# A change to a kernel

A Trainium2 kernel in raw Bass. Each change is traced through the code before it is run; then its result is given, and at the end why.

## The inputs

From the reference program:

~~~python
kernel_name = 'mk_early_fusion_d1_tok_img1024_r4_c33859'
~~~

The reference program's inputs, by name, type and shape:

~~~text
x: float32 [8, 64, 256, 4]
txt: float32 [8, 128, 256]
L0_tok_Wq_w: float32 [64, 64]
L0_tok_Wq_b: float32 [64]
L0_tok_Wk_w: float32 [64, 64]
L0_tok_Wk_b: float32 [64]
L0_tok_Wv_w: float32 [64, 64]
L0_tok_Wv_b: float32 [64]
L0_tok_w_bias: float32 [256, 256]
L0_tok_out_w: float32 [256, 256]
L0_tok_out_b: float32 [256]
L0_tok_ln_g: float32 [256]
L0_tok_ln_b: float32 [256]
L0_tok_local_mask: bool [256, 256]
L0_attn_W_in: float32 [256, 1024]
L0_attn_conv_w: float32 [512, 4]
L0_attn_conv_b: float32 [512]
L0_attn_W_x: float32 [512, 48]
L0_attn_W_dt: float32 [16, 512]
L0_attn_b_dt: float32 [512]
L0_attn_A_log: float32 [512, 16]
L0_attn_D: float32 [512]
L0_attn_W_out: float32 [512, 256]
L0_attn_gamma: float32 [256]
L0_attn_beta: float32 [256]
L0_ffn_norm_w: float32 [256]
L0_ffn_w_macro: float32 [4, 256]
L0_ffn_w_micro: float32 [4, 2, 256]
L0_ffn_w1: float32 [8, 512, 256]
L0_ffn_w2: float32 [8, 256, 512]
~~~

## The kernel

This version passes the check below. Parts that the changes do not touch are left out, as marked.

~~~python
from contextlib import ExitStack
import concourse.bass as bass
from concourse import mybir
F32 = mybir.dt.float32
BF16 = mybir.dt.bfloat16
F16 = mybir.dt.float16
I32 = mybir.dt.int32
ACT = mybir.ActivationFunctionType
ALU = mybir.AluOpType
AX = mybir.AxisListType.X
P = 128
B, F, L, H = 8, 64, 256, 4
LT = 128
D = H * F
T = L + LT
TB = T // P
LB = L // P
KB = D // P
DIN = 2 * D
M = DIN // P
S = 16
R = D // 16
TAPS = 4
G, EPG = 4, 2
E = G * EPG
FF = 512
FB = FF // P
LOOPS = 2
NX = LOOPS * E
LOG = G + E
W_TOP = 2.0 ** 14
LN_EPS, RMS_EPS, TOP_EPS = 1e-5, 1e-6, 1e-9
ROWS = ("out_b", "ln_g", "ln_b", "gamma", "beta")
C_CONV, C_CONVB, C_BDT, C_D, C_A = 0, TAPS, TAPS + 1, TAPS + 2, TAPS + 3
CH = TAPS + 3 + S
BESIDE = [
# ... lines 37 to 44 left out
BETWEEN = 6
RING = 4
HALVES = 2
HM = M // HALVES
ON_POOL = tuple(range(S))
def schedule(mamba, experts):
    beside = [(at, name, k) for at, name, k in BESIDE if mamba]
    steps = [("load", 0)] if mamba else []
    def piece(name):
        return [(name, BETWEEN)] if mamba else []
    if not experts:
        order = [(name, k) for _, name, k in beside]
        for before, maxima in (("mix", 2), ("mix_out", 3), ("widen_x", 3)):
            for _ in range(maxima):
                order.insert(order.index((before, 0)), ("w1_max", sum(name == "w1_max" for name, _ in order)))
        order.insert(order.index(("widen_x", 0)), ("w1_scale", 0))
        at = order.index(("widen_z", 0)) + 1
        order[at:at] = [("widen_z", m) for m in range(1, M)]
        for e in range(E):
            order.insert(order.index(("decay", 2 * e)) + 1, ("w1_split", e))
        steps += order
    else:
        steps += [("logits", 0), ("shift", 0)] + [beside.pop(0)[1:] for _ in range(2 * mamba)]
        units = [("weigh", 0)]
        for n in range(1, NX + 1):
            ups = [("up", n, 0), ("up", n, 1)] if n < NX else []
            downs = [("down", n - 1, 0), ("down", n - 1, 1)]
            if n == E:
                gate = [("widen_z", m) for m in range(1, M)] if mamba else []
                units += downs + piece("scan_in") + [("square", 1)] + gate[:2] + [("route", 1)] + piece("scan_run")
                units += [("low", 1)] + gate[2:] + piece("scan_out") + ups[:1] + [("logits", 1), ("shift", 1)] + ups[1:]
                units += [("weigh", 1)]
            elif n == 3:
                units += ups + downs
            else:
                for j in range(2):
                    units += ups[j:j + 1] + downs[j:j + 1]
        units.append(("store", 0))
        done = 0
        for unit in units:
            while unit[0] in ("up", "down") and beside and beside[0][0] <= done:
                steps.append(beside.pop(0)[1:])
            steps.append(unit)
            done += unit[0] in ("up", "down")
        steps += [one[1:] for one in beside]
    steps = [one if len(one) == 2 else (one[0], one[1:]) for one in steps]
    if mamba:
        steps += [("up", (NX, 0)), ("up", (NX, 1)), ("handover", 0)]
    placed = []
    for name, k in steps:
        placed.append((name, k))
        if name == "scan" and (k != BETWEEN or not experts):
            placed += [("scan_in", k), ("scan_run", k), ("scan_out", k)]
            if k < S - 1:
                placed.append(("sum_y", k))
        if name == "scan_out":
            placed.append(("sum_y", k))
    return placed
def fusion_kernel(nc, x, txt, w_qkv, w_bias_t, mask_t, out_w, rows, w_in, chan, w_x, w_dt, w_out,
                  w_route, norm_w, w1, w2, ident, pick, lower, rows_c, out):
    with ExitStack() as ctx:
        def sb(name, shape, dt=F32):
            return ctx.enter_context(nc.sbuf_tensor(name, shape, dt))
        def pb(name, shape):
            return ctx.enter_context(nc.psum_tensor(name, shape, F32))
        sems = {}
        def sem(name):
            sems[name] = ctx.enter_context(nc.semaphore(name))
            return sems[name]
        W1 = sb("W1", [P, 2, E, KB, FF], F16)
        W2 = sb("W2", [P, E, FB, D])
        WIN = sb("WIN", [P, KB, 2 * DIN])
        WX = sb("WX", [P, M, P])
        WDT = sb("WDT", [R, DIN])
        WOUT = sb("WOUT", [P, M, D])
        OW = sb("OW", [P, KB, D])
        WQ = sb("WQ", [F + 1, 4 * F])
        EWT = sb("EWT", [P, LB, L])
        ROW = sb("ROW", [P, len(ROWS), D])
        CHAN = sb("CHAN", [P, M, CH])
        WRF = sb("WRF", [P, KB, LOG])
        WR = sb("WR", [P, 2, KB, LOG], F16)
        NW = sb("NW", [P, KB])
        WMAX = sb("WMAX", [P, E + 1, KB])
        TOPW = sb("TOPW", [P, 4])
        WSCALE = sb("WSCALE", [P, KB])
        UNSCALE = sb("UNSCALE", [P, 1])
        IDENT = sb("IDENT", [P, P])
        PICKF = sb("PICKF", [P, 2 * S])
        PICK = sb("PICK", [P, 2 * S], BF16)
        LOWER = sb("LOWER", [P, TB, G * G])
        HALF = sb("HALF", [P, TB])
        X = sb("X", [F + 1, H, L])
        YTT = sb("YTT", [P, KB, L])
# ... lines 139 to 141 left out
        STAT = sb("STAT", [P, TB, 6])
        MV = sb("MV", [P, TB, 2])
        VE = sb("VE", [P, TB])
        RSTD = sb("RSTD", [P, TB])
        U = sb("U", [P, M, T])
        SZ = sb("SZ", [P, M, T])
        DT = sb("DT", [64, T])
        BC3 = sb("BC3", [P, T], BF16)
        DEL = sb("DEL", [P, M, T])
        DU = sb("DU", [P, M, T])
        Y = sb("Y", [P, M, T])
        DA = sb("DA", [P, 2, M, T])
        CB = sb("CB", [P, RING, T])
        HS = sb("HS", [P, M, T])
        HC = sb("HC", [P, 2, M, T])
        XB, EX, CONV = DU, HS, HS
        OPE, LNO = HC[:, 0], HC[:, 1]
        scratch = HC[:, :, :, :].rearrange("p a m t -> p (a m t)")
        EK = scratch[:, 0:1024].rearrange("p (b n) -> p b n", b=LB)
        SG = scratch[:, 1024:1536].rearrange("p (b n) -> p b n", b=LB)
        RES = scratch[:, 1536:2048].rearrange("p (b n) -> p b n", b=LB)
        YT = scratch[:, 2048:2560].rearrange("p (b n) -> p b n", b=LB)
        DD = scratch[:, 2560:3072].rearrange("p (b n) -> p b n", b=LB)
        REST = scratch[:, 2048:2048 + T]
        HI = scratch[:, 2560:2560 + T // 2].bitcast(BF16)
        MASK = scratch[:, 0:LB * L].bitcast(I32).rearrange("p (b n) -> p b n", b=LB)
        H2 = sb("H2", [P, TB, D])
        Z = sb("Z", [P, TB, D])
        ZN = sb("ZN", [P, TB, D])
        OUT = scratch[:, 0:TB * D].rearrange("p (b n) -> p b n", b=TB)
        ZNT = sb("ZNT", [P, LOOPS, 2, KB, T], F16)
        HH = sb("HH", [P, 2, FB, T])
        STAGE = HH[:, :, :, :].rearrange("p a f t -> p (a f t)").rearrange("p (s k n) -> p s k n", s=3, k=KB)
        SS = sb("SS", [P, TB])
        SSE = sb("SSE", [P, TB])
        RMS = sb("RMS", [P, TB])
        LG = sb("LG", [P, TB, LOG])
        PR = sb("PR", [P, TB, LOG])
        MX = sb("MX", [P, TB, 1 + G])
        SM = sb("SM", [P, TB, 1 + G])
        RK = sb("RK", [P, 2, TB, G * G])
        RANK = sb("RANK", [P, TB, G])
        TOP = sb("TOP", [P, 5, TB, G])
        TS = sb("TS", [P, 2, TB])
        YS = sb("YS", [P, TB, D])
        COMB = sb("COMB", [P, LOOPS, TB, E])
        HP = pb("HP", [P, 2, 512])
        YP = pb("YP", [P, 2, 512])
        MP = pb("MP", [P, 4, 512])
        DB = MP[:, 0:2, :].rearrange("p b n -> p (b n)")[:, 0:HM * T]
        def states(k):
            return (HS[:, :, :], HC[:, 0], HC[:, 1])[k % 3]
        def y_out(tb):
            return YP[:, tb // 2, (tb % 2) * D:(tb % 2 + 1) * D]
        BANKS = (3, 0, 1, 3)
        GATE_BANK = (MP[:, 1, 0:T], HP[:, 0, 0:T], HP[:, 1, 0:T], YP[:, 0, 0:T])
        ZTP = (MP[:, 2:4], HP)
        LGP = YP[:, 1, D:D + TB * LOG]
        weights_in = ctx.enter_context(nc.semaphore("weights_in"))
        early_in = ctx.enter_context(nc.semaphore("early_in"))
        prepared_late = ctx.enter_context(nc.semaphore("prepared_late"))
        w2_in = ctx.enter_context(nc.semaphore("w2_in"))
        v_prep = ctx.enter_context(nc.semaphore("v_prep"))
        prepared = ctx.enter_context(nc.semaphore("prepared"))
        prep_chain = ctx.enter_context(nc.semaphore("prep_chain"))
        arrived = ctx.enter_context(nc.semaphore("arrived"))
        go = ctx.enter_context(nc.semaphore("go"))
        sp_seen = ctx.enter_context(nc.semaphore("sp_seen"))
        x_in = sem("x_in")
        txt_in = sem("txt_in")
        v_chain = sem("v_chain")
# ... lines 213 to 260 left out
        ms_made = [sem(f"ms_made{j}") for j in range(LOOPS)]
        rms_made = [sem(f"rms_made{j}") for j in range(LOOPS)]
        zn_made = [sem(f"zn_made{j}") for j in range(LOOPS)]
        zn_turned = [sem(f"zn_turned{j}") for j in range(LOOPS)]
        znt_high = [sem(f"znt_high{j}") for j in range(LOOPS)]
        znt_low = [sem(f"znt_low{j}") for j in range(LOOPS)]
        logits_done = [sem(f"logits_done{j}") for j in range(LOOPS)]
        lg_shifted = [sem(f"lg_shifted{j}") for j in range(LOOPS)]
        lg_exped = [sem(f"lg_exped{j}") for j in range(LOOPS)]
        weighed = [sem(f"weighed{j}") for j in range(LOOPS)]
        squares = sem("squares")
        z_made = sem("z_made")
        w1_in = [sem(f"w1_in{j}") for j in range(3)]
        w1_maxed = sem("w1_maxed")
        top_in, top_out = sem("top_in"), sem("top_out")
        w1_scaled = sem("w1_scaled")
        w1_timed = sem("w1_timed")
        w1_high, w1_low = sem("w1_high"), sem("w1_low")
        hidden = sem("hidden")
        silued = sem("silued")
        y_done = sem("y_done")
        y_scaled = sem("y_scaled")
        y_added = sem("y_added")
        out_made = sem("out_made")
        stored = sem("stored")
        first, last = min(s.num for s in sems.values()), max(s.num for s in sems.values())
        assert last - first + 1 == len(sems)
        def run(eng, emit, meet):
            emit(eng, 0, True, False)
            meet(eng, 0)
            with eng.Fori(1, B) as i:
                emit(eng, i, True, True)
                meet(eng, i)
            emit(eng, B, False, True)
        def meet(eng, i):
            eng.drain().then_inc(arrived, 1)
            eng.wait_ge(go, i + 1)
        EARLY = [(EWT[:, :, :], w_bias_t), (X[0:F, :, :], x[0]), (WQ[:, :], w_qkv), (ROW[:, :, :], rows)]
        LATER = [(IDENT[:, :], ident), (OW[:, :, :], out_w), (WIN[:, :, :], w_in), (CHAN[:, :, :], chan),
                 (WX[:, :, :], w_x), (WDT[:, :], w_dt), (PICKF[:, :], pick), (WRF[:, :, :], w_route),
                 (NW[:, :], norm_w), (WOUT[:, :, :], w_out), (LOWER[:, :, :], lower)]
        def weights_ready(eng):
            eng.wait_ge(weights_in, 16 * len(LATER))
        block = ctx.enter_context(nc.Block())
        @block.sync
        def _(sp):
# ... lines 307 to 311 left out
            def emit(eng, i, mamba, experts):
                for stage, _k in schedule(mamba, experts):
                    if stage == "load":
                        ti = txt[i] if isinstance(i, int) else txt[bass.ds(i, 1), :, :].rearrange("a t d -> (a t) d")
                        eng.dma_start(H1[:, LB, :], ti).then_inc(txt_in, 16)
                    if stage == "turn_mixed":
                        eng.wait_ge(proj_done, LB)
                        xi = x[i + 1] if isinstance(i, int) else \
                            x[bass.ds(i + 1, 1), :, :, :].rearrange("a c h l -> (a c) h l")
                        eng.dma_start(X[0:F, :, :], xi).then_inc(x_in, 16)
                    if stage in ("w1_max", "w1_split"):
                        n = _k + (E if stage == "w1_split" else 0)
                        if 3 <= n < E + 3:
                            eng.wait_ge(w1_maxed, n - 2)
# ... lines 326 to 332 left out
                    if stage == "delta":
                        for n in range(RING):
                            eng.dma_start(CB[:, n, :], rows_c[S + n:S + n + 1, :].to_broadcast([P, T])).then_inc(c_in[n], 16)
                    if stage == "scan" and 1 <= _k <= S - RING:
                        n = _k + RING - 1
                        eng.wait_ge(hc_made, _k)
                        eng.dma_start(CB[:, n % RING, :], rows_c[S + n:S + n + 1, :].to_broadcast([P, T]))\
                            .then_inc(c_in[n % RING], 16)
                    if stage == "mamba_out" and not experts:
                        eng.dma_start(W2[:, :, :, :], w2).then_inc(w2_in, 16)
                        eng.wait_ge(w2_in, 16)
                    if stage == "handover":
                        eng.wait_ge(x_in, 16)
                    if stage == "store":
                        eng.wait_ge(out_made, 1)
                        if isinstance(i, int):
                            oi = out[i - 1].rearrange("(b p) d -> p b d", p=P)
                        else:
                            oi = out[bass.ds(i - 1, 1), :, :].rearrange("a (b p) d -> p (a b) d", p=P)
                        eng.dma_start(oi, OUT[:, :, :]).then_inc(stored, 16)
                        eng.wait_ge(stored, 16)
            def meet_sp(eng, i):
                turn = i + 1 if isinstance(i, int) else eng.snap(i + 1)
                eng.sem_inc(arrived, 1)
                eng.wait_ge(go, turn)
                eng.sem_inc(sp_seen, 1)
            run(sp, emit, meet_sp)
        @block.tensor
        def _(pe):
            pe.wait_ge(prepared, 2)
            def stay_warm(bank, n):
                for _ in range(n):
                    nc.tensor.matmul(bank, W1[:, 0, 0, 0, 0:P], ZNT[:, 0, 0, 0, :], start=True, stop=True)
            pe.wait_ge(early_in, 16 * (len(EARLY) + 1))
            def emit(pe, i, mamba, experts):
                ahead = 1 if experts else NX
                def mix_matmul(out_, lhsT, rhs, k, n):
                    return nc.tensor.matmul(out_, lhsT, rhs, start=(k == 0), stop=(k == n - 1))
                def second_layer(n, half):
                    if n:
                        pe.wait_ge(silued, FB * (n + 1 - ahead))
                    if n % E:
                        pe.wait_ge(y_scaled, TB * (n - 1 - n // E) + min(2 * half + 2, TB))
                    if n == E:
                        pe.wait_ge(y_added, TB * n)
                        if mamba:
                            pe.wait_ge(sz_made, M)
                    if n % E == 0 and half:
                        pe.wait_ge(lg_shifted[n // E], 2)
                    for tb in range(2 * half, min(2 * half + 2, TB)):
                        for fb in range(FB):
                            mm = mix_matmul(y_out(tb), HH[:, n % 2, fb, tb * P:(tb + 1) * P], W2[:, n % E, fb, :], fb, FB)
                    mm.then_inc(y_done, 1)
                for stage, k in schedule(mamba, experts):
                    if stage == "project":
                        for h in range(H):
                            mm = mix_matmul(MP[:, 2 * k + h // 2, (h % 2) * D:(h % 2 + 1) * D],
                                            X[:, h, k * P:(k + 1) * P], WQ[:, :], 0, 1)
                        mm.then_inc(proj_done, 1)
                    elif stage == "mix":
                        pe.wait_ge(kv_made, LB)
                        pe.wait_ge(res_made, LB)
                        pe.wait_ge(q_exped, LB)
                        for tb in range(LB):
                            for s in range(LB):
                                mm = mix_matmul(MP[:, tb, :], EWT[:, s, tb * P:(tb + 1) * P], EK[:, s, :], s, LB)
# ... lines 399 to 439 left out
                    elif stage == "widen_z":
                        if k == 0:
                            pe.wait_ge(xb_made, 3)
                        elif experts and k < 3:
                            pe.wait_ge(silued, FB * (E - ahead))
                        elif experts:
                            pe.wait_ge(y_added, TB * E)
                        for kb in range(KB):
                            mm = mix_matmul(GATE_BANK[k], WIN[:, kb, (M + k) * P:(M + k + 1) * P], X2T[:, kb, :], kb, KB)
# ... lines 449 to 467 left out
                    elif stage == "route":
                        if k:
                            pe.wait_ge(silued, FB * (E - ahead))
                            if mamba:
                                pe.wait_ge(sz_made, 3)
                            else:
                                stay_warm(HP[:, 0, 0:T], 20)
                        for tb in range(TB):
# ... lines 476 to 480 left out
                        if k and not mamba:
                            pe.wait_ge(y_added, TB * E)
                            stay_warm(YP[:, 0, 0:T], 12)
                    elif stage == "logits":
                        if k:
                            pe.wait_ge(y_added, TB * E)
                            pe.wait_ge(znt_low[k], 1)
                        for tb in range(TB):
# ... lines 489 to 493 left out
                        mm.then_inc(logits_done[k], 1)
                    elif stage == "up":
                        n, half = k
                        if half == 0 and n % E == 0:
                            pe.wait_ge(znt_low[n // E % LOOPS], 1)
                        for fb in (2 * half, 2 * half + 1):
                            before = FB * (n - ahead) + fb - 2
                            if before >= 0 and (n % E or half):
                                pe.wait_ge(silued, before + 1)
                            for kb in range(KB):
# ... lines 504 to 506 left out
                            mm.then_inc(hidden, 1)
                    elif stage == "down":
                        second_layer(*k)
            def meet_pe(pe, i):
                pe.drain().then_inc(arrived, 1)
                stay_warm(MP[:, 3, 0:T], 13)
                pe.wait_ge(go, i + 1)
            run(pe, emit, meet_pe)
        @block.scalar
        def _(act):
# ... lines 517 to 519 left out
            def prepare_late():
                act.wait_ge(weights_in, 16 * len(LATER))
                nc.scalar.activation(CHAN[:, :, C_A:], CHAN[:, :, C_A:], ACT.Exp).then_inc(prep_chain, 1)
                act.wait_ge(prep_chain, 2)
                nc.scalar.mul(CHAN[:, :, C_A:], CHAN[:, :, C_A:], -1.0).then_inc(prepared_late, 1)
                weights_ready(act)
            def emit(act, i, mamba, experts):
                ahead = 1 if experts else NX
                for stage, k in schedule(mamba, experts):
                    if stage == "project":
# ... lines 530 to 533 left out
                        nc.scalar.activation(SG[:, k, :].rearrange("p (h n) -> p h n", h=H), pj[:, :, 0:F],
                                             ACT.Exp, scale=-1.0).then_inc(q_exped, 1)
                    elif stage == "turn_mixed":
                        if not experts:
                            prepare_late()
                        act.wait_ge(yt_turned, 1)
                        nc.scalar.activation(YTT[:, :, :].rearrange("p k t -> p (k t)"), MP[:, 2, :],
                                             ACT.Copy).then_inc(ytt_copied, 1)
                    elif stage == "turn_x2":
                        act.wait_ge(x2_turned, 1)
                        nc.scalar.activation(X2T[:, :, :], MP[:, 0:KB, 0:T], ACT.Copy).then_inc(x2t_copied, 1)
                    elif stage == "widen_x":
                        act.wait_ge(widened, k + 1)
                        nc.scalar.activation(CONV[:, k, :], MP[:, (k + 2) % 4, 0:T], ACT.Identity,
                                             bias=CHAN[:, k, C_CONVB:C_CONVB + 1],
                                             scale=CHAN[:, k, TAPS - 1:TAPS]).then_inc(tap_made, 1)
                    elif stage == "u":
                        act.wait_ge(conv_done, k + 1)
# ... lines 552 to 555 left out
                    elif stage == "states_in":
                        act.wait_ge(dbc_done, 1)
                        nc.scalar.activation(DT[:, :], MP[0:64, 2, 0:T], ACT.Copy).then_inc(dt_copied, 1)
                    elif stage == "delta":
                        for m in range(M):
# ... lines 561 to 565 left out
                        act.wait_ge(abs_made, M)
                        nc.scalar.activation(EX[:, :, :], EX[:, :, :], ACT.Exp, scale=-1.0).then_inc(ex_made, 1)
                    elif stage == "ln":
                        act.wait_ge(ope_made, 1)
                        nc.scalar.activation(LNO, OPE, ACT.Ln).then_inc(ln_made, 1)
                    elif stage == "decay":
                        if k == 0:
                            act.wait_ge(del_made, 1)
                            if not experts:
                                act.wait_ge(prepared_late, 2)
                        for kk in (k, k + 1):
                            if kk >= 2:
                                act.wait_ge(scanned, HALVES * (kk - 1))
                            for m in range(M):
                                ins = nc.scalar.activation(DA[:, kk % 2, m, 1:], DEL[:, m, 1:], ACT.Exp,
                                                           scale=CHAN[:, m, C_A + kk:C_A + kk + 1])
                            ins.then_inc(da_made, 1)
                    elif stage == "square" and k:
                        for tb in range(TB):
                            act.wait_ge(y_added, TB * (E - 1) + tb + 1)
                            nc.scalar.activation(ZN[:, tb, :], Z[:, tb, :], ACT.Square,
                                                 accum_out=SS[:, tb:tb + 1]).then_inc(squares, 1)
                    elif stage == "low":
                        act.wait_ge(zn_turned[k], 1)
                        nc.scalar.activation(ZNT[:, k, 0], ZTP[k][:, :, 0:T], ACT.Copy).then_inc(znt_high[k], 1)
                    elif stage == "shift":
                        act.wait_ge(lg_shifted[k], 2)
                        nc.scalar.activation(PR[:, :, :], LG[:, :, :], ACT.Exp).then_inc(lg_exped[k], 1)
                    elif stage == "down" and k[0] % E < E - 1:
                        n, half = k
                        for tb in range(2 * half, min(2 * half + 2, TB)):
                            act.wait_ge(y_done, 2 * n + half + 1)
                            if n:
                                act.wait_ge(y_added, TB * (n - 1) + tb + 1)
                            if n % E == 0 and tb == 0:
                                act.wait_ge(weighed[n // E], 1)
                            nc.scalar.activation(YS[:, tb, :], y_out(tb), ACT.Copy,
                                                 scale=COMB[:, n // E, tb, n % E:n % E + 1]).then_inc(y_scaled, 1)
                    elif stage == "up":
                        n, half = k
                        if half == 0:
                            if experts and n >= 2:
                                act.wait_ge(y_done, 2 * (n - 1))
                            if not experts:
                                act.wait_ge(w1_low, E)
                        for fb in (2 * half, 2 * half + 1):
                            act.wait_ge(hidden, FB * (n - ahead) + fb + 1)
                            nc.scalar.activation(HH[:, n % 2, fb, :], HP[:, fb % 2, 0:T], ACT.Silu,
                                                 scale=UNSCALE[:, 0:1]).then_inc(silued, 1)
                    elif stage == "w1_split":
                        act.wait_ge(w1_scaled, 1)
                        act.wait_ge(w1_in[(E + k) % 3], 16 * ((E + k) // 3 + 1))
                        slot = STAGE[:, (E + k) % 3]
                        for kb in range(KB):
                            nc.scalar.activation(slot[:, kb, :], slot[:, kb, :], ACT.Copy,
                                                 scale=WSCALE[:, kb:kb + 1]).then_inc(w1_timed, 1)
                        act.wait_ge(w1_timed, KB * (k + 1))
                        nc.scalar.activation(W1[:, 0, k], slot, ACT.Copy).then_inc(w1_high, 1)
                    elif stage == "handover":
                        act.wait_ge(z_made, 1)
                        if experts:
                            act.wait_ge(out_made, 1)
                        nc.scalar.activation(H2[:, :, :], H1[:, :, :], ACT.Copy).then_inc(h2_copied, 1)
            run(act, emit, meet)
        @block.vector
        def _(dve):
# ... lines 632 to 641 left out
            def emit(dve, i, mamba, experts):
                count = [0]
                def link(ins):
                    count[0] += 1
                    ins.then_inc(v_chain, 1)
                    dve.wait_ge(v_chain, count[0])
                def variance(src, var):
                    for tb in range(TB if src is not None else 0):
                        ins = v.bn_stats(STAT[:, tb, :], src[:, tb, :])
                        if tb < TB - 1:
                            ins.then_inc(v_chain, 1)
                            count[0] += 1
                    link(ins)
                    for tb in range(TB):
                        ins = v.bn_aggr(MV[:, tb, :], STAT[:, tb, :])
                        if tb < TB - 1:
                            ins.then_inc(v_chain, 1)
                            count[0] += 1
                    link(ins)
                    v.tensor_scalar(VE[:, :], MV[:, :, 1], LN_EPS, None, ALU.add).then_inc(var, 1)
                def normalise(dst, src, blocks, rstd):
                    dve.wait_ge(rstd, 1)
                    for tb in range(blocks):
                        ins = v.tensor_scalar(dst[:, tb, :], src[:, tb, :], MV[:, tb, 0:1], RSTD[:, tb:tb + 1],
                                              ALU.subtract, ALU.mult)
                        if tb < blocks - 1:
                            ins.then_inc(v_chain, 1)
                            count[0] += 1
                    return ins
                def add_expert(n, half):
                    for tb in range(2 * half, min(2 * half + 2, TB)):
                        dve.wait_ge(y_done, 2 * n + half + 1)
                        dve.wait_ge(y_added, TB * n)
                        v.scalar_tensor_tensor(out=Z[:, tb, :], in0=y_out(tb), scalar=COMB[:, n // E, tb, n % E:n % E + 1],
                                               in1=Z[:, tb, :], op0=ALU.mult, op1=ALU.add).then_inc(y_added, 1)
                def wide(ap):
                    return ap.rearrange("p m t -> p (m t)")
                def into_states(k, half):
                    n = HALVES * k + half
                    if n:
                        dve.wait_ge(scanned, n)
                    own = slice(HM * half, HM * (half + 1))
                    v.tensor_tensor(DB.rearrange("p (m t) -> p m t", m=HM), DU[:, own, :],
                                    MP[:, 2 + k % 2, 0:T].unsqueeze(1).to_broadcast([P, HM, T]), ALU.mult).then_inc(db_made, 1)
                for stage, k in schedule(mamba, experts):
                    if stage == "project":
                        pj = MP[:, 2 * k:2 * k + 2, :].rearrange("p b (h n) -> p (b h) n", n=D)
                        dve.wait_ge(k_exped, k + 1)
                        dve.wait_ge(q_exped, k + 1)
                        v.tensor_tensor(EK[:, k, 0:D].rearrange("p (h n) -> p h n", h=H),
                                        EK[:, k, D:].rearrange("p (h n) -> p h n", h=H),
                                        pj[:, :, 2 * F:3 * F], ALU.mult).then_inc(kv_made, 1)
                        v.tensor_tensor(RES[:, k, :].rearrange("p (h n) -> p h n", h=H),
                                        ROW[:, 0, :].rearrange("p (h n) -> p h n", h=H),
                                        pj[:, :, 3 * F:4 * F], ALU.add).then_inc(res_made, 1)
                    elif stage == "mix":
                        dve.wait_ge(q_exped, LB)
                        dve.wait_ge(mixed, LB)
                        link(v.scalar_tensor_tensor(out=DD[:, :, :], in0=SG[:, :, :], scalar=1.0,
                                                    in1=MP[:, 0:LB, D:], op0=ALU.add, op1=ALU.mult))
                        link(v.reciprocal(DD[:, :, :], DD[:, :, :]))
                        v.tensor_tensor(YT[:, :, :], DD[:, :, :], MP[:, 0:LB, 0:D], ALU.mult).then_inc(yt_made, 1)
                    elif stage == "turn_mixed" and not experts:
                        dve.wait_ge(weights_in, 16 * len(LATER))
                        v.tensor_copy(PICK[:, :], PICKF[:, :]).then_inc(prepared_late, 1)
                        weights_ready(dve)
                    elif stage == "mix_out":
                        dve.wait_ge(out_projected, 1)
                        dve.wait_ge(res_made, LB)
                        link(v.tensor_tensor(H1[:, 0:LB, :], RES[:, :, :],
                                             MP[:, 3, :].rearrange("p (b n) -> p b n", b=LB), ALU.add))
                        dve.wait_ge(txt_in, 16)
                        variance(H1, var1)
# ... lines 715 to 718 left out
                    elif stage == "widen_x":
                        dve.wait_ge(tap_made, k + 1)
                        xin = MP[:, (k + 2) % 4, 0:T]
                        for j in range(1, TAPS):
                            ins = v.scalar_tensor_tensor(out=CONV[:, k, j:], in0=xin[:, 0:T - j],
                                                         scalar=CHAN[:, k, TAPS - 1 - j:TAPS - j],
                                                         in1=CONV[:, k, j:], op0=ALU.mult, op1=ALU.add)
                            if j < TAPS - 1:
                                link(ins)
                            else:
                                ins.then_inc(conv_done, 1)
                    elif stage == "states_in":
# ... lines 731 to 744 left out
                    elif stage == "delta":
                        for m in range(M):
                            dve.wait_ge(abs_made, m + 1)
                            v.tensor_scalar(XB[:, m, :], MP[:, BANKS[m], 0:T], CHAN[:, m, C_BDT:C_BDT + 1], None,
                                            ALU.add).then_inc(xb_made, 1)
                        dve.wait_ge(xb_made, M)
                        dve.wait_ge(ex_made, 1)
                        v.tensor_scalar(OPE, EX[:, :, :], 1.0, None, ALU.add).then_inc(ope_made, 1)
                        dve.wait_ge(ope_made, 1)
                        link(v.scalar_tensor_tensor(out=wide(EX[:, :, :]), in0=wide(OPE), scalar=-1.0, in1=wide(EX[:, :, :]),
                                                    op0=ALU.add, op1=ALU.subtract))
                        link(v.scalar_tensor_tensor(out=wide(EX[:, :, :]), in0=wide(XB[:, :, :]), scalar=0.0,
                                                    in1=wide(EX[:, :, :]), op0=ALU.max, op1=ALU.subtract))
                        dve.wait_ge(ln_made, 1)
                        v.tensor_tensor(DEL[:, :, :], LNO, EX[:, :, :], ALU.add).then_inc(del_made, 1)
                        dve.wait_ge(del_made, 1)
                        dve.wait_ge(u_made, M)
# ... lines 762 to 767 left out
                    elif stage == "scan_run":
                        dve.wait_ge(da_made, k + 1)
                        if k >= 3:
                            dve.wait_ge(y_summed, k - 2)
                        for half in range(HALVES):
                            if half:
                                into_states(k, half)
                            dve.wait_ge(db_made, HALVES * k + half + 1)
                            own = slice(HM * half, HM * (half + 1))
                            v.tensor_tensor_scan(wide(states(k)[:, own, :]), wide(DA[:, k % 2, own]), DB, 0.0,
                                                 ALU.mult, ALU.add).then_inc(scanned, 1)
                    elif stage == "scan_out" and k not in ON_POOL:
                        dve.wait_ge(c_in[k % RING], 16 * (k // RING + 1))
                        dve.wait_ge(scanned, HALVES * (k + 1))
# ... lines 782 to 785 left out
                    elif stage == "mamba_out":
# ... lines 787 to 806 left out
                        link(v.tensor_tensor(SSE[:, :], SSE[:, :], RSTD[:, :], ALU.mult))
                        v.tensor_scalar(SSE[:, :], SSE[:, :], RMS_EPS, None, ALU.add).then_inc(ms_made[0], 1)
                        normalise(X2, H1, TB, rstd4).then_inc(z_made, 1)
                        dve.wait_ge(z_made, 1)
# ... lines 811 to 859 left out
                    elif stage == "weigh":
                        dve.wait_ge(lg_exped[k], 1)
                        macro = PR[:, :, 0:G]
                        micro = PR[:, :, G:].rearrange("p b (g e) -> p b g e", e=EPG)
                        link(v.tensor_reduce(SM[:, :, 0], macro, AX, ALU.add))
                        link(v.tensor_reduce(SM[:, :, 1:], micro, AX, ALU.add))
                        link(v.reciprocal(SM[:, :, :], SM[:, :, :]))
                        link(v.tensor_tensor(macro, macro, SM[:, :, 0:1].to_broadcast([P, TB, G]), ALU.mult))
# ... lines 868 to 875 left out
                        link(v.tensor_tensor(RK[:, 1], RK[:, 1], LOWER[:, :, :], ALU.mult))
                        link(v.tensor_tensor(RK[:, 0], RK[:, 0], RK[:, 1], ALU.add))
                        link(v.tensor_reduce(RANK[:, :, :], gt, AX, ALU.add))
                        kept, lead, share, second, weight = (TOP[:, j] for j in range(5))
                        link(v.scalar_tensor_tensor(out=kept, in0=RANK[:, :, :], scalar=1.5, in1=macro,
                                                    op0=ALU.is_lt, op1=ALU.mult))
                        link(v.tensor_reduce(TS[:, 0], kept, AX, ALU.add))
                        link(v.tensor_scalar(TS[:, 0], TS[:, 0], TOP_EPS, None, ALU.add))
                        link(v.reciprocal(TS[:, 1], TS[:, 0]))
                        link(v.tensor_tensor(kept, kept, TS[:, 1].unsqueeze(2).to_broadcast([P, TB, G]), ALU.mult))
                        link(v.tensor_tensor(lead, micro[:, :, :, 0], micro[:, :, :, 1], ALU.max))
                        link(v.tensor_scalar(share, lead, TOP_EPS, None, ALU.add))
                        link(v.reciprocal(share, share))
                        link(v.tensor_tensor(lead, lead, share, ALU.mult))
                        link(v.tensor_tensor(weight, lead, kept, ALU.mult))
                        link(v.tensor_tensor(second, micro[:, :, :, 1], micro[:, :, :, 0], ALU.is_gt))
                        comb = COMB[:, k].rearrange("p b (g e) -> p b g e", e=EPG)
                        link(v.tensor_tensor(comb[:, :, :, 1], second, weight, ALU.mult))
                        v.tensor_tensor(comb[:, :, :, 0], weight, comb[:, :, :, 1], ALU.subtract).then_inc(weighed[k], 1)
                    elif stage == "down" and k[0] % E == E - 1:
                        add_expert(*k)
                    elif stage == "store":
                        dve.wait_ge(y_added, TB * NX)
                        v.tensor_tensor(OUT[:, :, :], H2[:, :, :], Z[:, :, :], ALU.add).then_inc(out_made, 1)
                    elif stage == "handover":
                        if experts:
# ... lines 902 to 905 left out
        def _(pool):
            pool.wait_ge(prepared, 2)
            pool.wait_ge(early_in, 16 * (len(EARLY) + 1))
            def emit(pool, i, mamba, experts):
                g = nc.gpsimd
                def power(dst, src, var, rstd, n):
                    pool.wait_ge(var, n)
                    g.tensor_tensor(dst, src, HALF[:, :], ALU.pow).then_inc(rstd, 1)
                for stage, k in schedule(mamba, experts):
                    if stage == "turn_mixed" and not experts:
                        weights_ready(pool)
                    elif stage == "mix_out":
                        power(RSTD[:, :], VE[:, :], var1, rstd1, 1)
                        pool.wait_ge(h1_scaled, 1)
                        g.tensor_tensor(H1[:, 0:LB, :], X2[:, 0:LB, :], ROW[:, 1:2, :].to_broadcast([P, LB, D]),
                                        ALU.mult).then_inc(g_chain, 1)
                        pool.wait_ge(g_chain, 1)
                        g.tensor_tensor(H1[:, 0:LB, :], H1[:, 0:LB, :], ROW[:, 2:3, :].to_broadcast([P, LB, D]),
                                        ALU.add).then_inc(h1_made, 1)
                        power(RSTD[:, :], VE[:, :], var2, rstd2, 1)
                    elif stage == "states_in":
                        pool.wait_ge(u_made, M)
                        for m in range(M):
                            g.tensor_scalar(Y[:, m, :], U[:, m, :], CHAN[:, m, C_D:C_D + 1], None, ALU.mult)\
                                .then_inc(y_started, 1)
                        pool.wait_ge(y_started, M)
                    elif stage == "scan_out" and k in ON_POOL:
                        pool.wait_ge(scanned, HALVES * (k + 1))
                        pool.wait_ge(c_in[k % RING], 16 * (k // RING + 1))
                        if k:
                            pool.wait_ge(hc_made, k)
                        g.tensor_tensor(states(k), states(k), CB[:, k % RING, :].unsqueeze(1).to_broadcast([P, M, T]), ALU.mult)\
                            .then_inc(hc_made, 1)
                    elif stage == "sum_y":
                        pool.wait_ge(hc_made, k + 1)
                        if k:
                            pool.wait_ge(y_summed, k)
                        g.tensor_tensor(Y[:, :, :], Y[:, :, :], states(k), ALU.add).then_inc(y_summed, 1)
                    elif stage == "power3":
                        power(RSTD[:, :], VE[:, :], var3, rstd3, 1)
                    elif stage == "power4":
                        power(RSTD[:, :], VE[:, :], var4, rstd4, 1)
                    elif stage == "down" and k[0] % E < E - 1:
                        n, half = k
                        for tb in range(2 * half, min(2 * half + 2, TB)):
                            pool.wait_ge(y_scaled, TB * (n - n // E) + tb + 1)
                            if n:
                                pool.wait_ge(y_added, TB * (n - 1) + tb + 1)
                            g.tensor_tensor(Z[:, tb, :], Z[:, tb, :], YS[:, tb, :], ALU.add).then_inc(y_added, 1)
                    elif stage == "power_z" or (stage == "route" and k):
                        power(RMS[:, :], SSE[:, :], ms_made[k], rms_made[k], 1)
                    elif stage == "w1_scale":
                        pool.wait_ge(top_in, 1)
                        g.partition_all_reduce(TOPW[:, 1:2], TOPW[:, 0:1], P, bass.bass_isa.ReduceOp.max)\
                            .then_inc(top_out, 1)
                    elif stage == "w1_split":
                        pool.wait_ge(w1_high, k + 1)
                        g.tensor_tensor(W1[:, 1, k], STAGE[:, (E + k) % 3], W1[:, 0, k], ALU.subtract).then_inc(w1_low, 1)
            def meet_pool(pool, i):
                pool.wait_ge(arrived, 4)
                pool.drain()
                pool.sem_clear(range(first, last + 1))
                pool.sem_clear(arrived)
                pool.sem_inc(go, 1)
            run(pool, emit, meet_pool)
def _blocks(a, p=P):
    import numpy as np
    return np.ascontiguousarray(np.moveaxis(a.reshape(-1, p, *a.shape[1:]), 0, 1))
def kernel(**inputs):
    import numpy as np
# ... lines 976 to 1023 left out
    args = [nc.dram_tensor(f"in_{k}", v.shape, mybir.dt.from_np(v.dtype), kind="ExternalInput").ap()
            for k, v in arrays.items()]
    args.append(nc.dram_tensor("rows_c", (2 * S, T), F32, kind="Internal").ap())
    args.append(nc.dram_tensor("out_h", (B, T, D), F32, kind="ExternalOutput").ap())
# ... lines 1028 to 1031 left out
~~~

## The check

Each version is built for the chip and then run in the instruction-level simulator with its race detector on. The run must end, and the outputs must be finite and agree with the reference within bounds. A version can fail by a data race, a semaphore race, a deadlock, NaN or inf, wrong values, a read of memory that it has not written, or a refusal by the build. The simulator fills memory that was never written with NaN and refuses most reads of bytes that still belong to an earlier tile.

## Change 1, to the kernel above

~~~diff
--- before.py
+++ after.py
@@ -183,7 +183,6 @@
         RANK = sb("RANK", [P, TB, G])
         TOP = sb("TOP", [P, 5, TB, G])
         TS = sb("TS", [P, 2, TB])
-        YS = sb("YS", [P, TB, D])
         COMB = sb("COMB", [P, LOOPS, TB, E])
         HP = pb("HP", [P, 2, 512])
         YP = pb("YP", [P, 2, 512])
@@ -279,7 +278,6 @@
         hidden = sem("hidden")
         silued = sem("silued")
         y_done = sem("y_done")
-        y_scaled = sem("y_scaled")
         y_added = sem("y_added")
         out_made = sem("out_made")
         stored = sem("stored")
@@ -371,10 +369,9 @@
                 def second_layer(n, half):
                     if n:
                         pe.wait_ge(silued, FB * (n + 1 - ahead))
-                    if n % E:
-                        pe.wait_ge(y_scaled, TB * (n - 1 - n // E) + min(2 * half + 2, TB))
+                    if n:
+                        pe.wait_ge(y_added, TB * (n - 1) + min(2 * half + 2, TB))
                     if n == E:
-                        pe.wait_ge(y_added, TB * n)
                         if mamba:
                             pe.wait_ge(sz_made, M)
                     if n % E == 0 and half:
@@ -591,16 +588,6 @@
                     elif stage == "shift":
                         act.wait_ge(lg_shifted[k], 2)
                         nc.scalar.activation(PR[:, :, :], LG[:, :, :], ACT.Exp).then_inc(lg_exped[k], 1)
-                    elif stage == "down" and k[0] % E < E - 1:
-                        n, half = k
-                        for tb in range(2 * half, min(2 * half + 2, TB)):
-                            act.wait_ge(y_done, 2 * n + half + 1)
-                            if n:
-                                act.wait_ge(y_added, TB * (n - 1) + tb + 1)
-                            if n % E == 0 and tb == 0:
-                                act.wait_ge(weighed[n // E], 1)
-                            nc.scalar.activation(YS[:, tb, :], y_out(tb), ACT.Copy,
-                                                 scale=COMB[:, n // E, tb, n % E:n % E + 1]).then_inc(y_scaled, 1)
                     elif stage == "up":
                         n, half = k
                         if half == 0:
@@ -683,7 +670,12 @@
                     own = slice(HM * half, HM * (half + 1))
                     v.tensor_tensor(DB.rearrange("p (m t) -> p m t", m=HM), DU[:, own, :],
                                     MP[:, 2 + k % 2, 0:T].unsqueeze(1).to_broadcast([P, HM, T]), ALU.mult).then_inc(db_made, 1)
+                finished = []
                 for stage, k in schedule(mamba, experts):
+                    if stage in ("up", "down"):
+                        for n, half in finished:
+                            add_expert(n, half)
+                        finished = [k] if stage == "down" and k[0] % E < E - 1 else []
                     if stage == "project":
                         pj = MP[:, 2 * k:2 * k + 2, :].rearrange("p b (h n) -> p (b h) n", n=D)
                         dve.wait_ge(k_exped, k + 1)
@@ -945,13 +937,6 @@
                         power(RSTD[:, :], VE[:, :], var3, rstd3, 1)
                     elif stage == "power4":
                         power(RSTD[:, :], VE[:, :], var4, rstd4, 1)
-                    elif stage == "down" and k[0] % E < E - 1:
-                        n, half = k
-                        for tb in range(2 * half, min(2 * half + 2, TB)):
-                            pool.wait_ge(y_scaled, TB * (n - n // E) + tb + 1)
-                            if n:
-                                pool.wait_ge(y_added, TB * (n - 1) + tb + 1)
-                            g.tensor_tensor(Z[:, tb, :], Z[:, tb, :], YS[:, tb, :], ALU.add).then_inc(y_added, 1)
                     elif stage == "power_z" or (stage == "route" and k):
                         power(RMS[:, :], SSE[:, :], ms_made[k], rms_made[k], 1)
                     elif stage == "w1_scale":
~~~

### Trace

1. The diff, in order.
 - Buffers: `YS` ([P, 3, D], SBUF) goes.
 - Semaphores: `y_scaled` goes.
 - PE `second_layer`: the `y_scaled` wait and the `n == E` wait for `TB * n` go; every `n > 0` now waits `y_added >= TB*(n-1) + min(2*half+2, TB)`.
 - ScalarE: the "down" branch goes (reads `y_out`, `COMB`; writes `YS`), along with its waits on `y_done`, `y_added` and `weighed`.
 - VectorE: a list `finished` defers `add_expert(n, half)` to the next "up" or "down" step, for every expert but the last of a loop.
 - GpSimd: the "down" branch that added `YS` into `Z` goes.

2. Removed names. No printed line still uses `YS` or `y_scaled`. The assertion `last - first + 1 == len(sems)` counts entries made through `sem()`, and one entry goes from a run allocated in sequence, so the range stays dense. `sem_clear(range(first, last + 1))` still covers the rest. SBUF shrinks.

3. Constants. `D = 4*64 = 256`, `T = 384`, `TB = 3`, `E = 8`, `NX = 16`. Half 0 covers tb 0 and 1, half 1 covers tb 2. `y_out(0)` and `y_out(1)` are the two halves of YP bank 0; `y_out(2)` is in YP bank 1.

4. Does PE overwrite a bank still being read? For n = 1, half 0, PE waits `y_added >= 2`: `add_expert(0,0)` has finished tb 0 and 1, so bank 0 is free. For half 1 it waits for 3, so tb 2 is read. At n = 5 the values are 14 and 15; at n = 15, 44 and 45. VectorE is now the only incrementer of `y_added`, each `add_expert` waits `y_added >= TB*n`, and program order makes the first two of each three tb 0 and 1. At n = 8 = E, half 0 now waits for 23 instead of 24; bank 0 needs only tb 0 and 1 of expert 7. Half 1 waits for 24 and for `lg_shifted[1]`. The bank use closes.

5. Is there a deadlock from the deferral? In the expert schedule the units are: weigh 0; up(1,0), down(0,0), up(1,1), down(0,1); up(2,0), down(1,0), up(2,1), down(1,1); then n = 3 has both ups, then both downs.
 VectorE flushes (0,0) at up(1,1), and (0,1) at up(2,0). PE needs `y_added >= 2` at down(1,0), which comes after both flushes. (1,0) is flushed at up(2,1), and (1,1) at up(3,0). (2,0) is flushed at down(2,1), (2,1) at up(4,0). PE at down(2,1) needs 6, supplied by (1,1).
 At n = 8 the units begin with down(7,0): it flushes (6,1), then the branch `k[0] % E == E - 1` runs `add_expert(7,0)`. Every flush waits for a `y_done` whose matmuls precede it in the shared schedule. No cycle appears. At the end, (14,1) is flushed at down(15,0), and 15 is added directly, so `store` gets `y_added >= 48`.

6. Are the operands of `scalar_tensor_tensor` legal? `in0` is in PSUM, `in1` (`Z`) and the scalar (`COMB`) in SBUF; there is one tensor input from PSUM, which the Trainium skill's PSUM page allows. The last expert of each loop already had this form. HH reuse: ScalarE at "up" n >= 2 still waits `y_done >= 2*(n-1)`. The rebinding of `n` and `half` in `emit` touches nothing later that relies on them.

7. Is `Z` ordered? `add_expert(1,0)` waits `y_added >= 3`, which covers the tb adds of expert 0. ScalarE's "square" waits `TB*(E-1)+tb+1`, that is 22, 23, 24: these are expert 7's adds in order. `store` waits for 48. The chain closes for every n > 0. For n = 0 the write of `Z` in the earlier pass lies behind the drain in `meet`.

8. Who orders the read of `COMB`? It is written in "weigh" on VectorE. The even experts' weights come from the last instruction there: `v.tensor_tensor(comb[:, :, :, 0], weight, comb[:, :, :, 1], ALU.subtract).then_inc(weighed[k], 1)`. It is not wrapped in `link`, so VectorE does not wait for its completion. Before the change the consumer was ScalarE, which had `act.wait_ge(weighed[n // E], 1)`; expert 7 on VectorE was ordered through the `y_added` chain that began from that wait.
 The removed ScalarE block holds the only printed wait on `weighed`. `add_expert` has none: for n = 0 it waits `y_done >= 1` and `y_added >= 0`, and the second is always met.

9. Does `y_done >= 1` imply that the weighing is complete? It comes from PE's second_layer(0, 0): with n = 0 there is no `silued` or `y_added` wait, and with half = 0 no `lg_shifted` wait. PE's up(1,0) before it waits on nothing that comes after `weigh`: `n % E` is 1, and `before` is 4*0+0-2 < 0 for fb 0 and -1 for fb 1. So no path leads from `weighed[0]` to `y_done`.

10. Could another VectorE wait stand between? Take the last pass, `emit(eng, B, False, True)`: `beside` is empty, so after `weigh` 0 VectorE meets up(1,0) with an empty `finished`, down(0,0) which only records (0,0), and up(1,1), where `add_expert(0, 0)` is its next printed instruction. (A VectorE branch for "up" is not among the printed lines; some lines of emit are left out.) The read `scalar=COMB[:, 0, 0, 0:1]` is of an element the preceding VectorE instruction writes. The final `link` before it covers only `comb[:, :, :, 1]`.

11. Does order on one engine suffice? The Trainium skill's VectorE page says the drain between operations does not make a same-engine read-after-write safe, and that a [P,1] statistic used as the next operation's per-partition scalar was read stale in every trial without a semaphore. The code accordingly waits on its own semaphores, as in `dve.wait_ge(db_made, ...)` before the scan. This pair has no such wait.

12. The second loop repeats it: `weigh` 1, up(9,0), down(8,0), then `add_expert(8,0)` at up(9,1) with waits `y_done >= 17` and `y_added >= 24`. The latter is met by expert 7 and is older than `weigh` 1. `COMB[:, 1, tb, 0:1]` is unordered in the same way.

13. Weighing. PSUM banks, `Z`, counts and liveness hold. One fault remains: an unsynchronised write and read of `COMB` on VectorE, because the move to that engine dropped the wait on `weighed`. In the mixed passes a VectorE step from `beside` could come between, but in the final pass none is scheduled. The forecast is a report of a data race on `COMB`, before any effect on values matters.

Verdict before the run: it fails with a data race (chance of passing: 8 in 100).

### Result

The version failed with a data race.

~~~text
RaceCondition: Single-core race (core 0)
READ(COMB) without proper synchronization with prior op WRITE(COMB) which is DVE instruction #2055, but this READ is only synchronized with DVE instructions through #2054.
Prior Instruction I-3728 : DVE TensorTensor wait:S[v_chain]>=25 out=[dt.float32@COMB_set:[[48, 128], [2, 12]]] in=[dt.float32@TOP_set+48:[[60, 128], [1, 12]], dt.float32@COMB_set+1:[[48, 128], [2, 12]]] op=AluOpType.subtract  update:S[weighed0]++1
Current Instruction I-3731 : DVE TensorScalarPtr wait:S[y_added]>=0 out=[dt.float32@Z_set:[[768, 128], [1, 256]]] in=[dt.float32@YP_set:[[1024, 128], [1, 256]], dt.float32@COMB_set:[[48, 128], [1, 1]], dt.float32@Z_set:[[768, 128], [1, 256]]] op0=AluOpType.mult reverse0=False op1=AluOpType.add reverse1=False apply_transpose=False is_tensor_scalar_addr=False is_scalar_tensor_tensor=True is_tensor_tensor_scan=False negate_second_output=False  update:S[y_added]++1
~~~

## Trying a fix

Steps 8 to 11 found this fault. I-3728 is weigh 0's closing subtract, DVE instruction #2055, which raises `weighed0`; I-3731 is `add_expert(0, 0)`, held only by `y_added>=0`. The wait on `weighed` must move to VectorE; indexing by `n // E` also mends step 12.

~~~diff
--- before.py
+++ after.py
@@ -657,4 +657,6 @@
                     return ins
                 def add_expert(n, half):
+                    if n % E == 0 and half == 0:
+                        dve.wait_ge(weighed[n // E], 1)
                     for tb in range(2 * half, min(2 * half + 2, TB)):
                         dve.wait_ge(y_done, 2 * n + half + 1)
~~~

Both first reads, for n = 0 and n = 8, now follow completion of the weighing, and later experts follow those waits in VectorE order. `weigh` precedes each wait on the same engine, so no new deadlock is expected, and `weighed` is cleared between passes. The remaining risk is a second race in left-out lines, around `Z` or the moved `y_added` increments, which the first report stopped short of; the printed counts make that unlikely. Chance of passing: 88 in 100.

The patched version passed the check.

The run confirms that the added waits order the weighing before the reads in the simulator; the patched version was not run on a chip. It cures the fault and gives up no part of the change. "held only by `y_added>=0`" is false: `add_expert(0, 0)` also waits for `y_done` at 1. "must move to VectorE" is too strong: PE could wait on `weighed` before down(0,0) and down(8,0), and `y_done` would carry it.

## Why change 1 failed

The rule, for which the Trainium skill's VectorE page gives the ground, is this: in the check, a VectorE read of what an earlier VectorE instruction writes needs a semaphore wait that follows the write's completion, directly or through another engine, or an explicit drain between the two, since program order does not supply that order. Before the change, ScalarE's `act.wait_ge(weighed[n // E], 1)` protected these reads.

A chip can be harmed: the page reports that a [P,1] statistic from one VectorE operation, used as the scalar of the very next one with no semaphore between them, was read stale in every trial. This exact pair was not run on a chip.

The trace in hindsight. The forecast before the first run, a data race on `COMB`, was right. Steps 8 to 11 decided it, and they hold. Recounted: `y_added` 14 and 15 at n = 5, 44 and 45 at n = 15, 23 and 24 at n = 8; `y_done` 17 for expert 8; the flush order through the schedule. The patched version passes with the same bank waits and deferral, which bears out steps 4 to 7 in the simulator. Step 12's repeat at expert 8 was not reported, since the run stopped at the first race; the patch orders it too, though no run tested it alone. Steps 7 and 10 rested partly on left-out lines: the first write of `Z`, and any VectorE "up" branch.

To carry over. When work moves onto the engine that produces one of its operands, list the waits deleted with the old consumer, and check that the producer's last, unlinked instruction is still waited on before any read of what it writes, a per-partition scalar read among them.
